# A change to a kernel

A Trainium2 kernel in Tile for eight cores. Each change is traced through the code before it is run; then its result is given, and at the end why.

## The inputs

From the reference program:

~~~python
kernel_name = 'mk_adaln_d1_jaxref_r4_0504c2'
~~~

The reference program's inputs, by name, type and shape, before any split over the cores:

~~~text
L0_attn_x: bfloat16 [2, 2048, 256]
L0_attn_w_attn: bfloat16 [256, 2056]
L0_attn_w_proj: bfloat16 [1024, 256]
L0_attn_ln_w: bfloat16 [64]
L0_ffn_Wr: bfloat16 [8, 256]
L0_ffn_W1: bfloat16 [8, 256, 1024]
L0_ffn_b1: bfloat16 [8, 1024]
L0_ffn_W2: bfloat16 [8, 1024, 256]
L0_ffn_b2: bfloat16 [8, 256]
L0_ffn_fw1: bfloat16 [256, 1024]
L0_ffn_fb1: bfloat16 [1024]
L0_ffn_fw2: bfloat16 [1024, 256]
L0_ffn_fb2: bfloat16 [256]
L0_c: bfloat16 [2, 256]
L0_wmod: bfloat16 [256, 1536]
~~~

## The kernel

This version passes the check below.

~~~python
import math
import numpy as np
import concourse.bass as bass
from concourse import mybir
from concourse.act_sets import SETS
from concourse.kernels.custom_comms.operand import DstId, remote_transfer
from concourse.libnrt import PhysicalAddress, get_dma_mask_from_physical, logical_to_physical_core_id
F32 = mybir.dt.float32
BF16 = mybir.dt.bfloat16
U32 = mybir.dt.uint32
ALU = mybir.AluOpType
ACTF = mybir.ActivationFunctionType
AX = mybir.AxisListType
T = 2048
D = 256
NC4 = 4
E = 8
I = 1024
SLOT = 64
BIG = 1000.0
def input_shard_spec():
    return {"L0_attn_x": ("core_a", None, None), "L0_c": ("core_a", None)}
def _bf16(a):
    import ml_dtypes
    return np.asarray(a, dtype=np.float32).astype(ml_dtypes.bfloat16)
def _rope_tables():
    d = 64
    div = (2.0 * np.pi / float(T) ** (np.arange(0, d, 2, dtype=np.float32) / d)).astype(np.float32)
    ang = np.arange(T, dtype=np.float32)[:, None] * div[None, :]
    sin = np.repeat(np.sin(ang), 2, axis=-1).astype(np.float32)
    cos = np.repeat(np.cos(ang), 2, axis=-1).astype(np.float32)
    sgn = np.where(np.arange(d) % 2 == 0, -1.0, 1.0)
    cosT = np.concatenate([cos.T, cos.T], 0)
    sinT = np.concatenate([(sin * sgn).T, (sin * sgn).T], 0)
    return cosT, sinT
def _mean_free_basis():
    n = 64
    u = np.zeros((n, n))
    for k in range(1, n):
        u[k] = math.sqrt(2.0 / n) * np.cos(math.pi * (np.arange(n) + 0.5) * k / n)
    return u
NARMS = 512
LN_EXP_SET = next(i for i, s in enumerate(SETS) if s.name == "natural_log_exp_and_others")
def group_writes(arm):
    me, first = arm.logical, arm.logical - arm.logical % 4
    src = arm.pa.phys
    taken, res = 0, []
    for t in range(first, first + 4):
        dst = logical_to_physical_core_id(t, arm.node_id_4, trn_type="TRN2")
        free = get_dma_mask_from_physical(src, dst) & ~taken
        mine = [e for e in range(16) if free >> e & 1][:4]
        assert len(mine) == 4, (me, t, free)
        mask = sum(1 << e for e in mine)
        taken |= mask
        res.append((t, PhysicalAddress.from_phys(dst), mask))
    return res
def kernel(tc, ins, outs):
    nc = tc.nc
    out = outs[0]
    x = ins["L0_attn_x"]
    w_attn, w_proj, ln_w = ins["L0_attn_w_attn"], ins["L0_attn_w_proj"], ins["L0_attn_ln_w"]
    Wr, W1, b1, W2, b2 = (ins["L0_ffn_" + k] for k in ("Wr", "W1", "b1", "W2", "b2"))
    c_in, wmod = ins["L0_c"], ins["L0_wmod"]
    group = [list(range(8))]
    pid = nc.sync.partition_id()
    j = pid % 4
    cosT, sinT = _rope_tables()
    cos_d = nc.inline_tensor(_bf16(cosT), name="cosT")
    sin_d = nc.inline_tensor(_bf16(sinT), name="sinT")
    U = _mean_free_basis()
    ublk = np.zeros((128, 128))
    ublk[:64, :64] = U.T
    ublk[64:, 64:] = U.T
    ub_d = nc.inline_tensor(_bf16(ublk), name="ublk")
    ident_d = nc.inline_tensor(_bf16(np.eye(128)), name="identb")
    tri = np.triu(np.ones((128, 128)))
    stri = np.triu(np.ones((128, 128)), 1)
    ohead = np.zeros((128, 128))
    ohead[:64, :64] = 1
    ohead[64:, 64:] = 1
    cb_d = nc.inline_tensor(_bf16(np.concatenate([stri, ohead], 1)), name="cbf")
    sqs = np.full((128, 1), 0.125)
    sqs[0] = sqs[64] = math.sqrt(1e-9) * (1 + 1e-6)
    cf = np.concatenate([np.eye(128), tri, np.ones((128, 128)), np.tile(np.arange(64.0), (128, 1))], 1).astype(np.float32)
    smalls = np.concatenate([sqs, np.full((128, 1), 1e-5), np.full((128, 1), math.e), np.full((128, 1), -0.5)], 1).astype(np.float32)
    sm_d = nc.inline_tensor(smalls, name="smalls")
    cf_d = nc.inline_tensor(cf, name="cf32")
    NCF = cf.shape[1]
    from contextlib import ExitStack
    with ExitStack() as st:
        const = st.enter_context(tc.tile_pool(name="const", bufs=1))
        wk = st.enter_context(tc.tile_pool(name="wk", bufs=2))
        sm = st.enter_context(tc.tile_pool(name="sm", bufs=4))
        pS = st.enter_context(tc.tile_pool(name="pS", bufs=4, space=bass.MemoryType.PSUM))
        pacc = st.enter_context(tc.tile_pool(name="pacc", bufs=2, space=bass.MemoryType.PSUM))
        pm_ = st.enter_context(tc.tile_pool(name="pm", bufs=2, space=bass.MemoryType.PSUM))
        att = ExitStack()
        apool = att.enter_context(tc.tile_pool(name="apool", bufs=5))
        ap1 = att.enter_context(tc.tile_pool(name="ap1", bufs=1))
        def sbank():
            return pS.tile([128, 512], F32, name="sb", tag="sb")
        def yacc(cols=512):
            return pacc.tile([128, cols], F32, name="yacc", tag="yacc")
        def acc(cols=512, dt=F32):
            return pm_.tile([128, cols], dt, name="acc", tag="acc")
        nc.scalar.add_instruction(mybir.InstLoadActFuncSet(act_func_set_id=LN_EXP_SET, name=nc.get_next_instruction_name(), ins=[], outs=[]))
        cfs = const.tile([128, NCF], F32, name="cfs")
        smc = const.tile([128, 4], F32, name="smc")
        cbs = const.tile([128, 256], BF16, name="cbs")
        identb = const.tile([128, 128], BF16, name="identb_s")
        ubs = const.tile([128, 128], BF16, name="ubs")
        cT = const.tile([128, 2], BF16, name="cT")
        wmod_s = ap1.tile([128, 2, 1536], BF16, name="wmod_s")
        xs = ap1.tile([128, 16, D], BF16, name="xs")
        wqk = ap1.tile([128, 2, 6, 64], BF16, name="wqk")
        wsw = ap1.tile([128, 2, 6, 64], BF16, name="wsw")
        wv0 = ap1.tile([128, 2, 128], BF16, name="wv0")
        wv = ap1.tile([128, 2, 130], BF16, name="wv")
        coss = ap1.tile([128, T], BF16, name="coss")
        sins = ap1.tile([128, T], BF16, name="sins")
        wp0 = ap1.tile([128, 4, 2, D], BF16, name="wp0")
        wpp = const.tile([128, 8, D], BF16, name="wpp")
        lnw = const.tile([128, 1], F32, name="lnw")
        lnwb = const.tile([128, 1], BF16, name="lnwb")
        xown = const.tile([128, 4, D], BF16, name="xown")
        wr0 = const.tile([8, D], BF16, name="wr0")
        b2s = const.tile([8, D], BF16, name="b2s")
        b1b = const.tile([64, 128], BF16, name="b1b")
        b1s = const.tile([128, E, 8], F32, name="b1s")
        w1s = const.tile([128, E, 2, I], BF16, name="w1s")
        w2s = const.tile([128, E, 8, D], BF16, name="w2s")
        xr = x[0].rearrange("(n p) d -> p n d", p=128)
        wmr = wmod.rearrange("(k p) n -> p k n", p=128)
        war = w_attn.rearrange("(k p) n -> p k n", p=128)
        nc.sync.dma_start(out=xs[:, 0:4, :], in_=xr[:, 0:4, :])
        nc.scalar.dma_start(out=cT[:], in_=c_in[0].rearrange("(k p) -> p k", p=128))
        nc.scalar.dma_start(out=wmod_s[:, :, 0:512], in_=wmr[:, :, 0:512])
        nc.scalar.dma_start(out=ubs[:], in_=ub_d[:, :])
        nc.sync.dma_start(out=smc[:], in_=sm_d[:, :])
        nc.sync.dma_start(out=identb[:], in_=ident_d[:, :])
        nc.sync.dma_start(out=wqk[:, :, 4:6, :].rearrange("p k h d -> p k (h d)"), in_=war[:, :, bass.ds(j * 128 + 1024, 128)])
        for kt in range(2):
            for a in range(2):
                nc.sync.dma_start(out=wqk[:, kt, 2 * a:2 * a + 2, :],
                                  in_=war[:, kt, bass.ds(j * 256, 256)].rearrange("p (v a d) -> p a v d", v=2, a=2)[:, a])
        nc.sync.dma_start(out=wv0[:], in_=war[:, :, bass.ds(j * 128 + 1536, 128)])
        nc.sync.dma_start(out=wv[:, :, 128:130], in_=war[:, :, bass.ds(j * 2 + 2048, 2)])
        nc.sync.dma_start(out=coss[:, 0:1024], in_=cos_d[:, 0:1024])
        nc.sync.dma_start(out=sins[:, 0:1024], in_=sin_d[:, 0:1024])
        nc.sync.dma_start(out=xs[:, 4:8, :], in_=xr[:, 4:8, :])
        nc.sync.dma_start(out=cfs[:], in_=cf_d[:, :])
        nc.sync.dma_start(out=cbs[:], in_=cb_d[:, :])
        nc.sync.dma_start(out=wmod_s[:, :, 512:1536], in_=wmr[:, :, 512:1536])
        nc.sync.dma_start(out=xs[:, 8:12, :], in_=xr[:, 8:12, :])
        nc.sync.dma_start(out=coss[:, 1024:2048], in_=cos_d[:, 1024:2048])
        nc.sync.dma_start(out=sins[:, 1024:2048], in_=sin_d[:, 1024:2048])
        nc.sync.dma_start(out=xs[:, 12:16, :], in_=xr[:, 12:16, :])
        for s in range(2):
            nc.sync.dma_start(out=lnwb[64 * s:64 * s + 64, :], in_=ln_w.rearrange("(p o) -> p o", o=1))
        for s in range(4):
            src = w_proj[s * 256:s * 256 + 256, :].rearrange("(v q d) n -> v d q n", v=2, q=2)
            for v in range(2):
                nc.sync.dma_start(out=wp0[64 * v:64 * v + 64, s, :, :], in_=src[v])
        xown_r = x[0].rearrange("(c q) d -> q c d", q=512)
        nc.sync.dma_start(out=xown[:], in_=xown_r[bass.ds(j * 128, 128), :, :])
        nc.sync.dma_start(out=wr0[:], in_=Wr[:, :])
        nc.sync.dma_start(out=b2s[:], in_=b2[:, :])
        nc.sync.dma_start(out=b1b[:], in_=b1.rearrange("e (m p) -> (e m) p", p=128))
        for e in range(E):
            nc.sync.dma_start(out=w1s[:, e, :, :], in_=W1[e].rearrange("(k p) n -> p k n", p=128))
            nc.sync.dma_start(out=w2s[:, e, :, :], in_=W2[e].rearrange("(m p) n -> p m n", p=128))
        ident_f = cfs[:, 0:128]
        tri_f = cfs[:, 128:256]
        ones_f = cfs[:, 256:384]
        iota64 = cfs[:, 384:448]
        sqscale = smc[:, 0:1]
        eps5 = smc[:, 1:2]
        euler = smc[:, 2:3]
        mhalf = smc[:, 3:4]
        stri_b = cbs[:, 0:128]
        ohead_b = cbs[:, 128:256]
        sg = const.tile([128, 2], F32, name="sg")
        sil = const.tile([128, 2], BF16, name="sil")
        silb = ap1.tile([128, 2, 128], BF16, name="silb")
        nc.scalar.activation(sg[:], cT[:], ACTF.Exp, scale=-1.0)
        nc.vector.tensor_scalar_add(sg[:], sg[:], 1.0)
        nc.vector.reciprocal(sg[:], sg[:])
        nc.vector.tensor_mul(sil[:], sg[:], cT[:])
        nc.vector.tensor_copy(silb[:], sil[:].unsqueeze(2).broadcast_to([128, 2, 128]))
        modc = const.tile([128, 8], F32, name="modc")
        gates = const.tile([128, 2, D], F32, name="gates")
        def mod_half(hf):
            pm = acc(4)
            for i in range(4):
                m = 6 * hf + i
                for kt in range(2):
                    nc.tensor.matmul(pm[:, i:i + 1], lhsT=wmod_s[:, kt, m * 128:(m + 1) * 128], rhs=sil[:, kt:kt + 1],
                                     start=(kt == 0), stop=(kt == 1))
            nc.vector.tensor_copy(modc[:, 4 * hf:4 * hf + 2], pm[:, 0:2])
            nc.vector.tensor_scalar_add(modc[:, 4 * hf + 2:4 * hf + 4], pm[:, 2:4], 1.0)
        def gate_rows():
            for i, m in enumerate((2, 5)):
                pg = acc(D)
                for kt in range(2):
                    nc.tensor.matmul(pg[:], lhsT=silb[:, kt, :], rhs=wmod_s[:, kt, m * D:(m + 1) * D],
                                     start=(kt == 0), stop=(kt == 1))
                yield
                sgn = wk.tile([128, D], F32, name="sgn")
                gv = gates[:, i, :]
                nc.vector.tensor_copy(gv, pg[:])
                nc.vector.tensor_scalar(sgn[:], gv, 0.0, 2.0, ALU.is_ge, ALU.mult)
                nc.vector.scalar_tensor_tensor(gv, gv, -1.0, gv, ALU.mult, ALU.max)
                nc.vector.tensor_scalar_max(gv, gv, 0.25)
                nc.vector.scalar_tensor_tensor(gv, sgn[:], -1.0, gv, ALU.add, ALU.mult)
                load["D"] += 1500
                yield
        wvT = ap1.tile([128, 256], BF16, name="wvT")
        def qkv_weights():
            nc.gpsimd.tensor_copy(wsw[:, :, :, 0::2], wqk[:, :, :, 1::2])
            nc.gpsimd.tensor_copy(wsw[:, :, :, 1::2], wqk[:, :, :, 0::2])
            pt = acc(256, BF16)
            for kt in range(2):
                nc.tensor.transpose(pt[:, kt * 128:kt * 128 + 128], wv0[:, kt, :], identb[:])
            nc.vector.tensor_copy(wvT[:], pt[:])
            pv = acc(256)
            for kt in range(2):
                nc.tensor.matmul(pv[:, kt * 128:kt * 128 + 128], lhsT=wvT[:, kt * 128:kt * 128 + 128], rhs=ubs[:], start=True, stop=True)
            nc.vector.tensor_copy(wv[:, :, 0:128], pv[:].rearrange("p (k n) -> p k n", k=2))
        hT = ap1.tile([128, 2, T], BF16, name="hT")
        qT = ap1.tile([128, 3, T], BF16, name="qT")
        vs = ap1.tile([128, 16, 2, 64], BF16, name="vs")
        run = const.tile([128, 2], F32, name="run")
        nc.vector.memset(run[:], 0.0)
        load = {"A": 0.0, "D": 0.0, "P": 0.0}
        def ln_qkv(c):
            mv = sm.tile([128, 4, 2], F32, name="mv")
            for i in range(4):
                if i % 2 == 0:
                    yield
                bs = sm.tile([128, 6], F32, name="bs")
                nc.vector.bn_stats(bs[:], xs[:, 4 * c + i, :])
                nc.vector.bn_aggr(mv[:, i, :], bs[:])
                load["D"] += 410
                if i % 2:
                    yield
            yield
            rs = sm.tile([128, 4], F32, name="rs")
            nc.scalar.activation(rs[:], mv[:, :, 1], ACTF.Ln, bias=eps5)
            nc.scalar.activation(rs[:], rs[:], ACTF.Exp, scale=-0.5)
            load["A"] += 300
            yield
            xn = wk.tile([128, 4, D], BF16, name="xn")
            for i in range(4):
                if i % 2 == 0:
                    yield
                nc.vector.tensor_scalar(xn[:, i, :], xs[:, 4 * c + i, :], mv[:, i, 0:1], rs[:, i:i + 1], ALU.subtract, ALU.mult)
                load["D"] += 256
                if i % 2:
                    yield
            yield
            yield
            pt = acc(1024, BF16)
            for kt in range(2):
                for i in range(4):
                    nc.tensor.transpose(pt[:, kt * 512 + i * 128:kt * 512 + i * 128 + 128], xn[:, i, kt * 128:kt * 128 + 128], identb[:])
            yield
            for kt in range(2):
                nc.scalar.activation(hT[:, kt, c * 512:c * 512 + 512], pt[:, kt * 512:kt * 512 + 512], ACTF.Identity,
                                     bias=modc[:, kt:kt + 1], scale=modc[:, 2 + kt:3 + kt])
                load["A"] += 664
            yield
            yield
            yield
            cs = slice(c * 512, c * 512 + 512)
            pz = acc(8)
            pzr = pz[:].rearrange("p (i n) -> p i n", i=4)
            for i in range(4):
                for kt in range(2):
                    lh = hT[:, kt, c * 512 + i * 128:c * 512 + i * 128 + 128]
                    nc.tensor.matmul(pzr[:, i, :], lhsT=lh, rhs=wv[:, kt, 128:130], start=(kt == 0), stop=(kt == 1))
            yield
            z = sm.tile([128, 4, 2], F32, name="z")
            az = sm.tile([128, 4, 2], F32, name="az")
            lg = sm.tile([128, 8, 2], F32, name="lg")
            nc.vector.tensor_scalar_add(z[:], pzr[:, :, :], 6.906768)
            nc.vector.scalar_tensor_tensor(az[:], z[:], -1.0, z[:], ALU.mult, ALU.max)
            yield
            late = []
            for m in (2, 0, 1):
                pq = [acc(), acc()]
                for w_i, w in ((1, wsw), (0, wqk)):
                    for kt in range(2):
                        nc.tensor.matmul(pq[w_i][:], lhsT=w[:, kt, 2 * m:2 * m + 2, :].rearrange("p h d -> p (h d)"),
                                         rhs=hT[:, kt, cs], start=(kt == 0), stop=(kt == 1))
                yield
                if m == 2:
                    nc.scalar.activation(az[:], az[:], ACTF.Exp, scale=-1.0)
                    nc.scalar.activation(az[:], az[:], ACTF.Ln, bias=1.0)
                    load["A"] += 200
                t2 = wk.tile([128, 512], BF16, name="t2")
                m1 = wk.tile([128, 512], BF16, name="m1")
                nc.scalar.copy(t2[:], pq[1][:])
                nc.vector.tensor_mul(m1[:], pq[0][:], coss[:, cs])
                nc.gpsimd.tensor_mul(t2[:], t2[:], sins[:, cs])
                load["A"] += 478
                load["D"] += 602 + 335
                load["P"] += 1107
                for m_, m1_, t2_ in late:
                    nc.vector.tensor_add(qT[:, m_, cs], m1_[:], t2_[:])
                late = [(m, m1, t2)]
                yield
                if m == 2:
                    yield
                    nc.vector.scalar_tensor_tensor(lg[:, 0:4, :], z[:], 0.0, az[:], ALU.min, ALU.subtract)
                    nc.vector.tensor_copy(lg[:, 4, :], run[:])
                    for i in range(3):
                        nc.vector.tensor_add(lg[:, 5 + i, :], lg[:, 4 + i, :], lg[:, i, :])
                    nc.vector.tensor_add(run[:], lg[:, 7, :], lg[:, 3, :])
                    load["D"] += 450
                    yield
            pv, pG = acc(), acc(8)
            pvr = pv[:].rearrange("p (i n) -> p i n", i=4)
            nc.tensor.matmul(pG[:], lhsT=tri_f, rhs=lg[:, 0:4, :].rearrange("p a b -> p (a b)"), start=True, stop=False)
            nc.tensor.matmul(pG[:], lhsT=ones_f, rhs=lg[:, 4:8, :].rearrange("p a b -> p (a b)"), start=False, stop=True)
            for i in range(4):
                for kt in range(2):
                    lh = hT[:, kt, c * 512 + i * 128:c * 512 + i * 128 + 128]
                    nc.tensor.matmul(pvr[:, i, :], lhsT=lh, rhs=wv[:, kt, 0:128], start=(kt == 0), stop=(kt == 1))
            yield
            wdec = sm.tile([128, 4, 2], F32, name="wdec")
            nc.scalar.activation(wdec[:].rearrange("p a b -> p (a b)"), pG[:], ACTF.Exp, scale=-1.0)
            load["A"] += 100
            for m_, m1_, t2_ in late:
                nc.vector.tensor_add(qT[:, m_, cs], m1_[:], t2_[:])
            for i in range(4):
                nc.vector.tensor_mul(vs[:, 4 * c + i, :, :], pvr[:, i, :].rearrange("p (v d) -> p v d", v=2),
                                     wdec[:, i, :].unsqueeze(2).broadcast_to([128, 2, 64]))
            nc.vector.tensor_copy(vs[:, 4 * c:4 * c + 4, :, 0], wdec[:])
            load["D"] += 900
            yield
        yrecv = [const.tile([128, 4, 2, 128], BF16, name=f"yrecv{c}") for c in range(4)]
        sq_n = [0]
        ysends = {}
        def s_mm(c, p, si):
            off = max(0, si - 4 * c) * 128
            pss = [sbank(), sbank()]
            for h in range(2):
                hp = slice(64 * h, 64 * h + 64)
                nc.tensor.matmul(pss[h][:, off:], lhsT=qT[hp, 2, si * 128:si * 128 + 128],
                                 rhs=qT[hp, p, c * 512 + off:c * 512 + 512], start=True, stop=True)
            return c, p, si, off, pss, apool.tile([128, 2, 512], BF16, name="at", bufs=8)
        def squares(unit):
            c, p, si, off, pss, at = unit
            f = (512 - off) / 512
            for h in range(2):
                low = max(load.values()) - 2000
                for k in load:
                    load[k] = max(load[k], low)
                if load["A"] + 478 * f <= load["D"] + 598 * f:
                    nc.scalar.activation(at[:, h, off:], pss[h][:, off:], ACTF.Square)
                    load["A"] += 50 + 428 * f
                else:
                    s0 = apool.tile([128, 512], BF16, name="s0", bufs=4)
                    nc.vector.tensor_copy(s0[:, off:], pss[h][:, off:])
                    load["D"] += 65 + 533 * f
                    if load["P"] + 1107 * f < load["D"] + 335 * f + 1200:
                        nc.gpsimd.tensor_mul(at[:, h, off:], s0[:, off:], s0[:, off:])
                        load["P"] += 89 + 1018 * f
                    else:
                        nc.vector.tensor_mul(at[:, h, off:], s0[:, off:], s0[:, off:])
                        load["D"] += 65 + 270 * f
            if si >= 4 * c:
                nc.gpsimd.affine_select(at[:, :, off:off + 128], at[:, :, off:off + 128], pattern=[[0, 2], [1, 128]],
                                        compare_op=ALU.is_ge, fill=0.0, base=0, channel_multiplier=-1)
                load["P"] += 351
        acs, sent, step_no = {}, {}, [0]
        def av(unit):
            c, p, si, off, _, at = unit
            first, last = si == 4 * c, si == (4 * c - 1 if c else 3)
            if first:
                acs[c, p] = yacc()
            for h in range(2):
                nc.tensor.matmul(acs[c, p][64 * h:64 * h + 64, off:], lhsT=vs[:, si, h, :], rhs=at[:, h, off:],
                                 start=first, stop=last, skip_group_check=True)
            return last
        def norm(cc, c, p):
            yield
            if p == 0:
                ysends[c] = apool.tile([128, 4, 2, 128], BF16, name="ysend", bufs=2)
            ysend, ac = ysends[c], acs[c, p]
            sq = wk.tile([128, 512], BF16, name="sq")
            nc.scalar.activation(sq[:], ac[:], ACTF.Square, scale=sqscale)
            load["A"] += 571
            yield
            pV = acc()
            nc.tensor.matmul(pV[:], lhsT=ohead_b, rhs=sq[:], start=True, stop=True)
            yield
            r = wk.tile([128, 512], F32, name="r")
            nc.scalar.activation(r[:], pV[:], ACTF.Ln)
            nc.scalar.activation(r[:], r[:], ACTF.Exp, scale=-0.5)
            load["A"] += 998
            yield
            yield
            nc.vector.tensor_mul(ysend[:, 0:4, p, :], ac[:].rearrange("p (s t) -> p s t", s=4), r[:].rearrange("p (s t) -> p s t", s=4))
            load["D"] += 602
            yield
            if p == 1:
                yield
                yield
                yield
                exchange(cc, c)
                sent[c] = step_no[0]
                yield
        def exchange(cc, c):
            ysend, recv = ysends[c], cc.sems[c]
            for arm in tc.SwitchCoreId([mybir.EngineType.Pool], n=NARMS):
                cc.remote_dma_fused([
                    remote_transfer(
                        dst_ids=[DstId(rid=pa.rid, pnc=pa.pnc)], dma_engine_mask=mask, remote_sem=recv.sem,
                        src=ysend[:, t % 4, :, :], dst=yrecv[c][:, arm.logical % 4, :, :])
                    for t, pa, mask in group_writes(arm)
                ])
            cc.wait_inc(recv, 16, acquire=[yrecv[c][:]])
        def proj_weights():
            yield
            nc.vector.tensor_copy(lnw[:], lnwb[:])
            ul = ap1.tile([128, 128], BF16, name="ul")
            nc.vector.tensor_scalar_mul(ul[:], ubs[:], lnw[:])
            yield
            for sp in range(0, 8, 2):
                pws = [acc(D), acc(D)]
                for i in range(2):
                    nc.tensor.matmul(pws[i][:], lhsT=ul[:], rhs=wp0[:, sp // 2, i, :], start=True, stop=True)
                yield
                for i in range(2):
                    nc.vector.tensor_mul(wpp[:, sp + i, :], pws[i][:], gates[:, 0, :])
                load["D"] += 670
                yield
        wrT = const.tile([128, 2, 8], F32, name="wrT")
        b2g = const.tile([8, D], BF16, name="b2g")
        def router_weights():
            pr, pb = acc(16, BF16), acc(64, BF16)
            for kt in range(2):
                nc.tensor.transpose(pr[:, kt * 8:kt * 8 + 8], wr0[:, kt * 128:kt * 128 + 128], identb[0:8, 0:8])
            nc.tensor.transpose(pb[:], b1b[:], identb[0:64, 0:64])
            yield
            nc.vector.tensor_copy(wrT[:].rearrange("p a b -> p (a b)"), pr[:])
            nc.vector.tensor_mul(b2g[:], b2s[:], gates[0:8, 1, :])
            nc.vector.tensor_copy(b1s[:].rearrange("p a b -> p (a b)"), pb[:])
            yield
        x1 = const.tile([128, 4, D], F32, name="x1")
        xg = const.tile([128, 2, E, 4, SLOT], BF16, name="xg")
        selw = const.tile([128, 4, E, SLOT], BF16, name="selw")
        wtT = const.tile([8, 4, 128], BF16, name="wtT")
        def token_tile(c):
            pp = acc(D)
            for sp in range(8):
                nc.tensor.matmul(pp[:], lhsT=yrecv[c][:, sp // 2, sp % 2, :], rhs=wpp[:, sp, :], start=(sp == 0), stop=(sp == 7))
            yield
            nc.vector.tensor_add(x1[:, c, :], pp[:], xown[:, c, :])
            bs = sm.tile([128, 6], F32, name="bs")
            mv = sm.tile([128, 2], F32, name="mv2")
            nc.vector.bn_stats(bs[:], x1[:, c, :])
            nc.vector.bn_aggr(mv[:], bs[:])
            load["D"] += 750
            yield
            yield
            rs = sm.tile([128, 1], F32, name="rs2")
            if c < 3:
                nc.scalar.activation(rs[:], mv[:, 1:2], ACTF.Ln, bias=eps5)
                nc.scalar.activation(rs[:], rs[:], ACTF.Exp, scale=-0.5)
            else:
                nc.gpsimd.tensor_scalar_add(rs[:], mv[:, 1:2], 1e-5)
                nc.gpsimd.tensor_tensor(rs[:], rs[:], mhalf, ALU.pow)
                load["P"] += 700
            yield
            yield
            xnf = wk.tile([128, D], F32, name="xnf")
            xnb = wk.tile([128, D], BF16, name="xnb")
            nc.vector.tensor_scalar(xnf[:], x1[:, c, :], mv[:, 0:1], rs[:], ALU.subtract, ALU.mult)
            nc.vector.tensor_copy(xnb[:], xnf[:])
            load["D"] += 530
            yield
            pt = acc(256)
            for kt in range(2):
                nc.tensor.transpose(pt[:, kt * 128:kt * 128 + 128], xnf[:, kt * 128:kt * 128 + 128], ident_f)
            yield
            h2T = wk.tile([128, 2, 128], F32, name="h2T")
            for kt in range(2):
                nc.vector.tensor_scalar(h2T[:, kt, :], pt[:, kt * 128:kt * 128 + 128], modc[:, 6 + kt:7 + kt], modc[:, 4 + kt:5 + kt], ALU.mult, ALU.add)
            load["D"] += 640
            yield
            pl = acc(8)
            for kt in range(2):
                nc.tensor.matmul(pl[:], lhsT=h2T[:, kt, :], rhs=wrT[:, kt, :], start=(kt == 0), stop=(kt == 1))
            yield
            lgt = sm.tile([128, 8], F32, name="lgt")
            nc.vector.tensor_copy(lgt[:], pl[:])
            top = sm.tile([128, 8], F32, name="top")
            idx = sm.tile([128, 8], U32, name="idx")
            idf = sm.tile([128, 2], F32, name="idf")
            nc.vector.max(top[:], lgt[:])
            nc.vector.max_index(idx[:], top[:], lgt[:])
            nc.vector.tensor_copy(idf[:], idx[:, 0:2])
            oh = sm.tile([128, 2, 8], F32, name="oh")
            for i in range(2):
                nc.vector.tensor_scalar(oh[:, i, :], iota64[:, 0:8], idf[:, i:i + 1], None, ALU.is_equal)
            w12 = sm.tile([128, 2], F32, name="w12")
            ex = sm.tile([128, 1], F32, name="ex")
            nc.vector.tensor_sub(ex[:], top[:, 1:2], top[:, 0:1])
            if c < 3:
                nc.scalar.activation(ex[:], ex[:], ACTF.Exp)
            else:
                nc.gpsimd.tensor_tensor(ex[:], euler, ex[:], ALU.pow)
            load["D"] += 550
            yield
            yield
            nc.vector.tensor_scalar_add(w12[:, 0:1], ex[:], 1.0)
            nc.vector.reciprocal(w12[:, 0:1], w12[:, 0:1])
            nc.vector.tensor_mul(w12[:, 1:2], ex[:], w12[:, 0:1])
            match = sm.tile([128, 8], BF16, name="match")
            nc.vector.tensor_add(match[:], oh[:, 0, :], oh[:, 1, :])
            wt = sm.tile([128, 8], F32, name="wt")
            nc.vector.tensor_scalar_mul(wt[:], oh[:, 0, :], w12[:, 0:1])
            nc.vector.scalar_tensor_tensor(wt[:], oh[:, 1, :], w12[:, 1:2], wt[:], ALU.mult, ALU.add)
            load["D"] += 550
            yield
            pos = acc(8)
            nc.tensor.matmul(pos[:], lhsT=stri_b, rhs=match[:], start=True, stop=True)
            yield
            slot = sm.tile([128, 8], F32, name="slot")
            nc.vector.tensor_scalar(slot[:], match[:], -BIG, BIG, ALU.mult, ALU.add)
            nc.vector.tensor_add(slot[:], slot[:], pos[:])
            sel = wk.tile([128, E, SLOT], BF16, name="sel")
            nc.vector.tensor_tensor(sel[:], iota64.unsqueeze(1).broadcast_to([128, E, SLOT]),
                                    slot[:].unsqueeze(2).broadcast_to([128, E, SLOT]), ALU.is_equal)
            nc.vector.tensor_mul(selw[:, c, :, :], sel[:], wt[:].unsqueeze(2).broadcast_to([128, E, SLOT]))
            wtb = sm.tile([128, 8], BF16, name="wtb")
            nc.vector.tensor_copy(wtb[:], wt[:])
            load["D"] += 1420
            yield
            pw = acc(128, BF16)
            nc.tensor.transpose(pw[0:8, :], wtb[:], identb[:])
            yield
            nc.vector.tensor_copy(wtT[:, c, :], pw[0:8, :])
            yield
            pgx = [acc(512), acc(512)]
            for kt in range(2):
                nc.tensor.matmul(pgx[kt][:], lhsT=xnb[:, kt * 128:kt * 128 + 128], rhs=sel[:].rearrange("p e s -> p (e s)"), start=True, stop=True)
            yield
            for kt in range(2):
                src = pgx[kt][:].rearrange("p (e s) -> p e s", e=E)
                if kt:
                    nc.scalar.activation(xg[:, kt, :, c, :], src, ACTF.Identity, bias=modc[:, 4 + kt:5 + kt], scale=modc[:, 6 + kt:7 + kt])
                else:
                    nc.vector.tensor_scalar(xg[:, kt, :, c, :], src, modc[:, 6 + kt:7 + kt], modc[:, 4 + kt:5 + kt], ALU.mult, ALU.add)
            load["D"] += 719
            load["A"] += 664
            yield
        def sel_transposes(ct):
            for eh in range(2):
                pst = sbank()
                for e in range(4 * eh, 4 * eh + 4):
                    for tau in range(2):
                        nc.tensor.matmul(pst[64 * tau:64 * tau + 64, e % 4 * 128:e % 4 * 128 + 128], lhsT=selw[:, 2 * ct + tau, e, :], rhs=identb[:],
                                         start=True, stop=True)
                nc.vector.tensor_copy(swT[:, ct, 4 * eh:4 * eh + 4, :].rearrange("p e t -> p (e t)"), pst[:])
        def expert1(e, ct):
            phs = [sbank(), sbank()]
            for hm in range(2):
                for m in range(4):
                    for kt in range(2):
                        nc.tensor.matmul(phs[hm][:, m * 128:m * 128 + 128], lhsT=w1s[:, e, kt, (4 * hm + m) * 128:(4 * hm + m) * 128 + 128],
                                         rhs=xg[:, kt, e, 2 * ct:2 * ct + 2, :].rearrange("p i s -> p (i s)"), start=(kt == 0), stop=(kt == 1))
            return phs
        def gelus(e, ct, phs):
            hb = moe.tile([128, 4, 128], F32, name="hb", bufs=3)
            nc.vector.tensor_add(hb[:], phs[0][:].rearrange("p (m s) -> p m s", m=4),
                                 b1s[:, e, 0:4].unsqueeze(2).broadcast_to([128, 4, 128]))
            nc.scalar.activation(gT[:, e, 0:4, ct * 128:ct * 128 + 128], hb[:], ACTF.Gelu)
            for m in range(4, 8):
                nc.scalar.activation(gT[:, e, m, ct * 128:ct * 128 + 128], phs[1][:, m * 128 - 512:m * 128 - 384], ACTF.Gelu, bias=b1s[:, e, m:m + 1])
        def expert2(e, ct):
            py = yacc(D)
            for m in range(8):
                nc.tensor.matmul(py[:], lhsT=gT[:, e, m, ct * 128:ct * 128 + 128], rhs=w2s[:, e, m, :], start=(m == 0), stop=(m == 7))
            return py
        def combine_start(ct):
            pcs = [acc(D) for _ in range(2)]
            for tau in range(2):
                nc.tensor.matmul(pcs[tau][:], lhsT=wtT[:, 2 * ct + tau, :], rhs=b2g[:], start=True, stop=False)
            return pcs
        def combine_add(ct, e, pcs):
            for tau in range(2):
                hp = slice(64 * tau, 64 * tau + 64)
                nc.tensor.matmul(pcs[tau][:], lhsT=swT[hp, ct, e, :], rhs=Y[hp, e, ct, :], start=False, stop=(e == E - 1))
        def combine_end(ct, pcs):
            for tau in range(2):
                nc.vector.tensor_add(obuf[:, 2 * ct + tau, :], pcs[tau][:], x1[:, 2 * ct + tau, :])
        def send_out(ct):
            with tc.collective(replica_groups=group, shared_outs=[every[ct][:]], sems=1) as cc:
                (recv,) = cc.sems
                inc = cc.remote_dma_broadcast_einops(every[ct][:], obuf[:, 2 * ct:2 * ct + 2, :], remote_sem=recv, repeat="R p c d -> S p R c d")
                cc.wait_inc(recv, inc, acquire=[every[ct][:]])
            for b in range(2):
                for k in range(2):
                    t0 = 512 * (2 * ct + k)
                    nc.sync.dma_start(out=out[b, t0:t0 + 512, :].rearrange("(j p) d -> p j d", p=128), in_=every[ct][:, 4 * b:4 * b + 4, k, :])
        def pump(g):
            return next(g, 0) is None and (next(g, 0) is None)
        def drain(*gens):
            gens = list(gens)
            while gens:
                gens = [g for g in gens if pump(g)]
        ET = mybir.EngineType
        order = {ET.PE, ET.Activation, ET.DVE, ET.Pool}
        with tc.manual_schedule(engines=order):
            mod_half(0)
            qkv_weights()
            g0, g1 = ln_qkv(0), ln_qkv(1)
            for _ in range(4):
                pump(g0)
            while pump(g0):
                pump(g1)
            drain(g1)
            mod_half(1)
        with tc.collective(replica_groups=group, shared_outs=[y[:] for y in yrecv], sems=4, alternate_barrier_sems=True) as cc:
            with tc.manual_schedule(engines=order):
                lnq = {2: ln_qkv(2), 3: ln_qkv(3)}
                bg = [(None, lnq[2]), (None, gate_rows()), (None, lnq[3]), (None, proj_weights()), (None, router_weights()),
                      (0, token_tile(0)), (1, token_tile(1)), (2, token_tile(2))]
                units = [(c, p, si) for c in range(NC4) for p in range(2) for si in list(range(4 * c, 4 * c + 4)) + list(range(4 * c))]
                pending, norms = [], []
                def ready(item):
                    need = item[0]
                    return need is None or (need in sent and step_no[0] >= sent[need] + 8)
                def finish(unit):
                    if av(unit):
                        norms.append(norm(cc, unit[0], unit[1]))
                for g in range(0, len(units), 2):
                    c = units[g][0]
                    while any(item[1] is lnq.get(c) for item in bg):
                        if not pump(bg[0][1]):
                            bg.pop(0)
                    cur = [s_mm(*u) for u in units[g:g + 2]]
                    pending.append(cur)
                    if len(pending) > 2:
                        for u in pending.pop(0):
                            finish(u)
                    for u in cur:
                        step_no[0] += 1
                        now = norms[:1] + [item[1] for item in bg[:1] if ready(item)]
                        live = [w for w in now if next(w, 0) is None]
                        squares(u)
                        live = [w for w in live if next(w, 0) is None]
                        for w in now:
                            if w not in live:
                                if w in norms:
                                    norms.remove(w)
                                else:
                                    bg.pop(0)
                for cur in pending:
                    for u in cur:
                        finish(u)
                drain(*norms)
                for item in bg:
                    drain(item[1])
        att.close()
        moe = st.enter_context(tc.tile_pool(name="moe", bufs=1, reuse_waits="tile"))
        swT = moe.tile([128, 2, E, 128], BF16, name="swT")
        gT = moe.tile([128, E, 8, 256], BF16, name="gT")
        Y = moe.tile([128, E, 2, D], BF16, name="Y")
        obuf = moe.tile([128, 4, D], BF16, name="obuf")
        every = moe.tile([128, 8, 2, D], BF16, name="every0"), moe.tile([128, 8, 2, D], BF16, name="every1")
        with tc.manual_schedule(engines=order):
            tt3 = token_tile(3)
            todo = [(ct, e) for ct in range(2) for e in range(E)]
            pcs = None
            sel_transposes(0)
            for n in range(len(todo) + 1):
                if n < len(todo):
                    ct, e = todo[n]
                    if n == E:
                        drain(tt3)
                        sel_transposes(1)
                    phs = expert1(e, ct)
                if n:
                    ct2, e2 = todo[n - 1]
                    py = expert2(e2, ct2)
                if n < len(todo):
                    gelus(e, ct, phs)
                if n:
                    nc.vector.tensor_mul(Y[:, e2, ct2, :], py[:], gates[:, 1, :])
                    if ct2 == 0 and e2 == E - 1:
                        pcs = combine_start(0)
                        for e_ in range(E):
                            combine_add(0, e_, pcs)
                        combine_end(0, pcs)
                        send_out(0)
                        pcs = combine_start(1)
                    elif ct2 == 1 and e2:
                        combine_add(1, e2 - 1, pcs)
                if 2 <= n < E:
                    pump(tt3)
                    pump(tt3)
            combine_add(1, E - 1, pcs)
            combine_end(1, pcs)
            send_out(1)
~~~

## The check

Each version is built for the chip and then run in the instruction-level simulator with its race detector on. The run must end, and the outputs must be finite and agree with the reference within bounds. A version can fail by a data race, a semaphore race, a deadlock, NaN or inf, wrong values, a read of memory that it has not written, or a refusal by the build. The simulator fills memory that was never written with NaN and refuses most reads of bytes that still belong to an earlier tile. Tile gives a tile its slot at its first write; tiles of one tag take their slots in the order in which the code first writes them, while other ready work may be reordered; a deadlock over slots is found when the kernel is built.

## Change 1, to the kernel above

~~~diff
--- before.py
+++ after.py
@@ -81,7 +81,7 @@
     cb_d = nc.inline_tensor(_bf16(np.concatenate([stri, ohead], 1)), name="cbf")
     sqs = np.full((128, 1), 0.125)
     sqs[0] = sqs[64] = math.sqrt(1e-9) * (1 + 1e-6)
-    cf = np.concatenate([np.eye(128), tri, np.ones((128, 128)), np.tile(np.arange(64.0), (128, 1))], 1).astype(np.float32)
+    cf = np.concatenate([np.eye(128), tri, np.ones((128, 128)), np.tile(np.arange(64.0), (128, 1)), np.tile(BIG + np.arange(64.0), (128, 1))], 1).astype(np.float32)
     smalls = np.concatenate([sqs, np.full((128, 1), 1e-5), np.full((128, 1), math.e), np.full((128, 1), -0.5)], 1).astype(np.float32)
     sm_d = nc.inline_tensor(smalls, name="smalls")
     cf_d = nc.inline_tensor(cf, name="cf32")
@@ -173,6 +173,7 @@
         tri_f = cfs[:, 128:256]
         ones_f = cfs[:, 256:384]
         iota64 = cfs[:, 384:448]
+        iota_b = cfs[:, 448:512]
         sqscale = smc[:, 0:1]
         eps5 = smc[:, 1:2]
         euler = smc[:, 2:3]
@@ -233,31 +234,26 @@
         nc.vector.memset(run[:], 0.0)
         load = {"A": 0.0, "D": 0.0, "P": 0.0}
         def ln_qkv(c):
+            yield
             mv = sm.tile([128, 4, 2], F32, name="mv")
+            bs = sm.tile([128, 4, 6], F32, name="bs")
             for i in range(4):
-                if i % 2 == 0:
-                    yield
-                bs = sm.tile([128, 6], F32, name="bs")
-                nc.vector.bn_stats(bs[:], xs[:, 4 * c + i, :])
-                nc.vector.bn_aggr(mv[:, i, :], bs[:])
-                load["D"] += 410
-                if i % 2:
-                    yield
+                nc.vector.bn_stats(bs[:, i, :], xs[:, 4 * c + i, :])
+            for i in range(4):
+                nc.vector.bn_aggr(mv[:, i, :], bs[:, i, :])
+            load["D"] += 1640
+            yield
             yield
             rs = sm.tile([128, 4], F32, name="rs")
             nc.scalar.activation(rs[:], mv[:, :, 1], ACTF.Ln, bias=eps5)
             nc.scalar.activation(rs[:], rs[:], ACTF.Exp, scale=-0.5)
             load["A"] += 300
             yield
+            yield
             xn = wk.tile([128, 4, D], BF16, name="xn")
             for i in range(4):
-                if i % 2 == 0:
-                    yield
                 nc.vector.tensor_scalar(xn[:, i, :], xs[:, 4 * c + i, :], mv[:, i, 0:1], rs[:, i:i + 1], ALU.subtract, ALU.mult)
-                load["D"] += 256
-                if i % 2:
-                    yield
-            yield
+            load["D"] += 1024
             yield
             pt = acc(1024, BF16)
             for kt in range(2):
@@ -268,8 +264,6 @@
                 nc.scalar.activation(hT[:, kt, c * 512:c * 512 + 512], pt[:, kt * 512:kt * 512 + 512], ACTF.Identity,
                                      bias=modc[:, kt:kt + 1], scale=modc[:, 2 + kt:3 + kt])
                 load["A"] += 664
-            yield
-            yield
             yield
             cs = slice(c * 512, c * 512 + 512)
             pz = acc(8)
@@ -308,16 +302,14 @@
                 for m_, m1_, t2_ in late:
                     nc.vector.tensor_add(qT[:, m_, cs], m1_[:], t2_[:])
                 late = [(m, m1, t2)]
-                yield
-                if m == 2:
-                    yield
+                if m == 0:
                     nc.vector.scalar_tensor_tensor(lg[:, 0:4, :], z[:], 0.0, az[:], ALU.min, ALU.subtract)
                     nc.vector.tensor_copy(lg[:, 4, :], run[:])
                     for i in range(3):
                         nc.vector.tensor_add(lg[:, 5 + i, :], lg[:, 4 + i, :], lg[:, i, :])
                     nc.vector.tensor_add(run[:], lg[:, 7, :], lg[:, 3, :])
                     load["D"] += 450
-                    yield
+                yield
             pv, pG = acc(), acc(8)
             pvr = pv[:].rearrange("p (i n) -> p i n", i=4)
             nc.tensor.matmul(pG[:], lhsT=tri_f, rhs=lg[:, 0:4, :].rearrange("p a b -> p (a b)"), start=True, stop=False)
@@ -406,8 +398,6 @@
             yield
             if p == 1:
                 yield
-                yield
-                yield
                 exchange(cc, c)
                 sent[c] = step_no[0]
                 yield
@@ -458,23 +448,25 @@
                 nc.tensor.matmul(pp[:], lhsT=yrecv[c][:, sp // 2, sp % 2, :], rhs=wpp[:, sp, :], start=(sp == 0), stop=(sp == 7))
             yield
             nc.vector.tensor_add(x1[:, c, :], pp[:], xown[:, c, :])
-            bs = sm.tile([128, 6], F32, name="bs")
+            bs = sm.tile([128, 6], F32, name="bs2")
             mv = sm.tile([128, 2], F32, name="mv2")
             nc.vector.bn_stats(bs[:], x1[:, c, :])
             nc.vector.bn_aggr(mv[:], bs[:])
-            load["D"] += 750
-            yield
-            yield
             rs = sm.tile([128, 1], F32, name="rs2")
+            load["D"] += 1000
             if c < 3:
+                yield
+                yield
                 nc.scalar.activation(rs[:], mv[:, 1:2], ACTF.Ln, bias=eps5)
                 nc.scalar.activation(rs[:], rs[:], ACTF.Exp, scale=-0.5)
+                load["A"] += 200
+                yield
+                yield
             else:
                 nc.gpsimd.tensor_scalar_add(rs[:], mv[:, 1:2], 1e-5)
                 nc.gpsimd.tensor_tensor(rs[:], rs[:], mhalf, ALU.pow)
-                load["P"] += 700
-            yield
-            yield
+                yield
+                yield
             xnf = wk.tile([128, D], F32, name="xnf")
             xnb = wk.tile([128, D], BF16, name="xnb")
             nc.vector.tensor_scalar(xnf[:], x1[:, c, :], mv[:, 0:1], rs[:], ALU.subtract, ALU.mult)
@@ -498,13 +490,8 @@
             nc.vector.tensor_copy(lgt[:], pl[:])
             top = sm.tile([128, 8], F32, name="top")
             idx = sm.tile([128, 8], U32, name="idx")
-            idf = sm.tile([128, 2], F32, name="idf")
             nc.vector.max(top[:], lgt[:])
             nc.vector.max_index(idx[:], top[:], lgt[:])
-            nc.vector.tensor_copy(idf[:], idx[:, 0:2])
-            oh = sm.tile([128, 2, 8], F32, name="oh")
-            for i in range(2):
-                nc.vector.tensor_scalar(oh[:, i, :], iota64[:, 0:8], idf[:, i:i + 1], None, ALU.is_equal)
             w12 = sm.tile([128, 2], F32, name="w12")
             ex = sm.tile([128, 1], F32, name="ex")
             nc.vector.tensor_sub(ex[:], top[:, 1:2], top[:, 0:1])
@@ -512,49 +499,45 @@
                 nc.scalar.activation(ex[:], ex[:], ACTF.Exp)
             else:
                 nc.gpsimd.tensor_tensor(ex[:], euler, ex[:], ALU.pow)
-            load["D"] += 550
-            yield
-            yield
+            oh = sm.tile([128, 2, 8], F32, name="oh")
+            nc.vector.tensor_tensor(oh[:], iota64[:, 0:8].unsqueeze(1).broadcast_to([128, 2, 8]),
+                                    idx[:, 0:2].unsqueeze(2).broadcast_to([128, 2, 8]), ALU.is_equal)
+            match = sm.tile([128, 8], BF16, name="match")
+            nc.vector.tensor_add(match[:], oh[:, 0, :], oh[:, 1, :])
+            load["D"] += 900
+            yield
+            pos = acc(8)
+            nc.tensor.matmul(pos[:], lhsT=stri_b, rhs=match[:], start=True, stop=True)
+            yield
+            slot = sm.tile([128, 8], F32, name="slot")
+            nc.vector.scalar_tensor_tensor(slot[:], match[:], BIG, pos[:], ALU.mult, ALU.add)
+            sel = wk.tile([128, E, SLOT], BF16, name="sel")
             nc.vector.tensor_scalar_add(w12[:, 0:1], ex[:], 1.0)
+            nc.vector.tensor_tensor(sel[:], iota_b.unsqueeze(1).broadcast_to([128, E, SLOT]),
+                                    slot[:].unsqueeze(2).broadcast_to([128, E, SLOT]), ALU.is_equal)
             nc.vector.reciprocal(w12[:, 0:1], w12[:, 0:1])
             nc.vector.tensor_mul(w12[:, 1:2], ex[:], w12[:, 0:1])
-            match = sm.tile([128, 8], BF16, name="match")
-            nc.vector.tensor_add(match[:], oh[:, 0, :], oh[:, 1, :])
-            wt = sm.tile([128, 8], F32, name="wt")
-            nc.vector.tensor_scalar_mul(wt[:], oh[:, 0, :], w12[:, 0:1])
-            nc.vector.scalar_tensor_tensor(wt[:], oh[:, 1, :], w12[:, 1:2], wt[:], ALU.mult, ALU.add)
-            load["D"] += 550
-            yield
-            pos = acc(8)
-            nc.tensor.matmul(pos[:], lhsT=stri_b, rhs=match[:], start=True, stop=True)
-            yield
-            slot = sm.tile([128, 8], F32, name="slot")
-            nc.vector.tensor_scalar(slot[:], match[:], -BIG, BIG, ALU.mult, ALU.add)
-            nc.vector.tensor_add(slot[:], slot[:], pos[:])
-            sel = wk.tile([128, E, SLOT], BF16, name="sel")
-            nc.vector.tensor_tensor(sel[:], iota64.unsqueeze(1).broadcast_to([128, E, SLOT]),
-                                    slot[:].unsqueeze(2).broadcast_to([128, E, SLOT]), ALU.is_equal)
-            nc.vector.tensor_mul(selw[:, c, :, :], sel[:], wt[:].unsqueeze(2).broadcast_to([128, E, SLOT]))
+            ohw = sm.tile([128, 2, 8], F32, name="ohw")
+            nc.vector.tensor_mul(ohw[:], oh[:], w12[:].unsqueeze(2).broadcast_to([128, 2, 8]))
             wtb = sm.tile([128, 8], BF16, name="wtb")
-            nc.vector.tensor_copy(wtb[:], wt[:])
-            load["D"] += 1420
+            nc.vector.tensor_add(wtb[:], ohw[:, 0, :], ohw[:, 1, :])
+            load["D"] += 1600
             yield
             pw = acc(128, BF16)
+            pgx = [acc(512), sbank()]
             nc.tensor.transpose(pw[0:8, :], wtb[:], identb[:])
+            for kt in range(2):
+                nc.tensor.matmul(pgx[kt][:], lhsT=xnb[:, kt * 128:kt * 128 + 128], rhs=sel[:].rearrange("p e s -> p (e s)"), start=True, stop=True)
             yield
             nc.vector.tensor_copy(wtT[:, c, :], pw[0:8, :])
-            yield
-            pgx = [acc(512), acc(512)]
-            for kt in range(2):
-                nc.tensor.matmul(pgx[kt][:], lhsT=xnb[:, kt * 128:kt * 128 + 128], rhs=sel[:].rearrange("p e s -> p (e s)"), start=True, stop=True)
-            yield
             for kt in range(2):
                 src = pgx[kt][:].rearrange("p (e s) -> p e s", e=E)
                 if kt:
                     nc.scalar.activation(xg[:, kt, :, c, :], src, ACTF.Identity, bias=modc[:, 4 + kt:5 + kt], scale=modc[:, 6 + kt:7 + kt])
                 else:
                     nc.vector.tensor_scalar(xg[:, kt, :, c, :], src, modc[:, 6 + kt:7 + kt], modc[:, 4 + kt:5 + kt], ALU.mult, ALU.add)
-            load["D"] += 719
+            nc.vector.tensor_mul(selw[:, c, :, :], sel[:], wtb[:].unsqueeze(2).broadcast_to([128, E, SLOT]))
+            load["D"] += 1500
             load["A"] += 664
             yield
         def sel_transposes(ct):
@@ -615,11 +598,13 @@
         ET = mybir.EngineType
         order = {ET.PE, ET.Activation, ET.DVE, ET.Pool}
         with tc.manual_schedule(engines=order):
+            g0, g1 = ln_qkv(0), ln_qkv(1)
+            for _ in range(3):
+                pump(g0)
             mod_half(0)
             qkv_weights()
-            g0, g1 = ln_qkv(0), ln_qkv(1)
-            for _ in range(4):
-                pump(g0)
+            pump(g0)
+            pump(g1)
             while pump(g0):
                 pump(g1)
             drain(g1)
@@ -627,42 +612,42 @@
         with tc.collective(replica_groups=group, shared_outs=[y[:] for y in yrecv], sems=4, alternate_barrier_sems=True) as cc:
             with tc.manual_schedule(engines=order):
                 lnq = {2: ln_qkv(2), 3: ln_qkv(3)}
-                bg = [(None, lnq[2]), (None, gate_rows()), (None, lnq[3]), (None, proj_weights()), (None, router_weights()),
+                bg = [(None, lnq[2]), (None, gate_rows()), (None, proj_weights()), (None, router_weights()), (None, lnq[3]),
                       (0, token_tile(0)), (1, token_tile(1)), (2, token_tile(2))]
                 units = [(c, p, si) for c in range(NC4) for p in range(2) for si in list(range(4 * c, 4 * c + 4)) + list(range(4 * c))]
-                pending, norms = [], []
+                pending, norms, active = [], [], []
                 def ready(item):
-                    need = item[0]
-                    return need is None or (need in sent and step_no[0] >= sent[need] + 8)
-                def finish(unit):
-                    if av(unit):
-                        norms.append(norm(cc, unit[0], unit[1]))
+                    return item[0] is None or (item[0] in sent and step_no[0] >= sent[item[0]] + 4)
                 for g in range(0, len(units), 2):
+                    step_no[0] += 1
                     c = units[g][0]
-                    while any(item[1] is lnq.get(c) for item in bg):
-                        if not pump(bg[0][1]):
-                            bg.pop(0)
+                    while lnq.get(c) in active:
+                        if not pump(lnq[c]):
+                            active.remove(lnq[c])
                     cur = [s_mm(*u) for u in units[g:g + 2]]
                     pending.append(cur)
+                    fresh = []
                     if len(pending) > 2:
                         for u in pending.pop(0):
-                            finish(u)
-                    for u in cur:
-                        step_no[0] += 1
-                        now = norms[:1] + [item[1] for item in bg[:1] if ready(item)]
-                        live = [w for w in now if next(w, 0) is None]
+                            if av(u):
+                                fresh.append(norm(cc, u[0], u[1]))
+                    while len(active) < 2 and bg and ready(bg[0]):
+                        active.append(bg.pop(0)[1])
+                    now = norms + active
+                    live = [w for w in now if next(w, 0) is None]
+                    for i, u in enumerate(cur):
                         squares(u)
-                        live = [w for w in live if next(w, 0) is None]
-                        for w in now:
-                            if w not in live:
-                                if w in norms:
-                                    norms.remove(w)
-                                else:
-                                    bg.pop(0)
+                        for w in list(live[i::2]):
+                            if next(w, 0) is not None:
+                                live.remove(w)
+                    norms = [w for w in norms if w not in now or w in live] + fresh
+                    active = [w for w in active if w in live]
                 for cur in pending:
                     for u in cur:
-                        finish(u)
+                        if av(u):
+                            norms.append(norm(cc, u[0], u[1]))
                 drain(*norms)
+                drain(*active)
                 for item in bg:
                     drain(item[1])
         att.close()
~~~

### Trace

1. The diff, in order.
 - `cf` gains 64 columns, `BIG + arange(64)`, and `iota_b = cfs[:, 448:512]`.
 - `ln_qkv`: `bs` becomes `[128,4,6]`, yields are dropped, and the `lg` work moves to `m == 0`.
 - `norm`: two yields fewer before `exchange`.
 - `token_tile`: `bs2`; one-hot compare, `slot`, `sel` and weights rewritten; `pgx = [acc(512), sbank()]` (tags `acc`, 2 banks, and `sb`, 4 banks).
 - First schedule block: `g0` is pumped before `mod_half(0)`.
 - Main loop: `step_no` counts groups; all norms plus two `active` generators run, where one norm and one item ran before.

2. Constants. `NCF = cf.shape[1]` becomes 512, so `cfs` and its DMA grow together, and `iota_b` is written by `cfs[:] <- cf_d`. A match gives `slot = 1000 + pos`, equal to `iota_b` at s = pos for pos < 64. A non-match gives pos ≤ 128, below 1000. The old result is kept. `scalar_tensor_tensor(slot, match, BIG, pos)` has one PSUM input, which the Trainium skill's PSUM page allows.

3. `idx[:, 0:2]` is a U32 stream compared with F32. VectorE computes in fp32 and converts integers, so values 0..7 are exact. `oh` and `match` keep their meaning. `wtb` is now rounded to bf16 before `selw`, which is bf16 anyway.

4. `lg` at `m == 0`: `az` is finished by the ACT `Exp`/`Ln` at `m == 2`, an earlier step, and `z` earlier still. `pG` reads `lg` later. `run` stays ordered: L2 ends in group 10, as counted below, before L3 starts.

5. Is `qT` for c = 3 ready if `lnq[3]` is not yet in `active`? The groups per c are 4, 8, 12, 16, so c = 2 starts at group 13 and c = 3 at group 25. Each live generator advances once in phase 1 and once in phase 2. Yields: `ln_qkv` 18, `gate_rows` 4, `proj_weights` 10, `router_weights` 2, `norm` 6 (p = 0) or 8 (p = 1), `token_tile` 14. All are even, so every generator ends in phase 1.
 - L2: groups 1–9, ends in 10. Gate: 1–2, ends in 3. Proj: 4–8, ends in 9. Router: 10, ends in 11.
 - L3 enters at 11, runs 11–19, ends in 20, before 25.
 The order of `bg` therefore supplies `qT` in time.

6. `yacc` (2 slots). The first `av` of (1,0) is in group 7 and needs (0,0) released by the `ysend` multiply, norm step 6. Norm(0,0) starts in group 5, so step 6 falls in phase 2 of group 7. Its `pV` matmul was issued in group 6, ahead of that `av` on PE, and the `s_mm` of group 7 also precedes it. The wait can be met.

7. `acc` has two slots, and generators now hold tiles across yields. Phase 1 runs `now` in order. Phase 2 runs `live[0::2]` after the first `squares` and `live[1::2]` after the second. With three live generators the order is w0, w1, w2, then w0, w2, then w1: the third reads before the second. Can a reader be queued ahead of the read that frees its producer's slot?

8. Group 6: [norm(0,0) step 3, L2 step 11, proj step 5]. PE writes `pV`, `pq[1]`, `pq[0]`, `pws[0]`, `pws[1]`. Phase 2 queues norm's ACT `Ln` first, which frees `pV` for `pq[0]`. Proj's DVE multiplies come before L2's DVE multiply, but `pq[1]` is read by `nc.scalar.copy(t2[:], pq[1][:])` on ACT. Nothing in front of that copy on ACT depends on proj, so it frees a slot for `pws[0]`, whose read frees one for `pws[1]`. This closes by the ACT copy. Group 8 has the same shape.

9. Group 18. Norm(0,1) starts at 7 and its step 8 (`exchange`) is in group 10, so `sent[0] = 10` and `token_tile(0)` is ready at 14. Its steps:
 - 14: `pp` matmul, then `x1`
 - 15: idle, then `rs`
 - 16: idle, then `xnf`
 - 17: `pt`, then `h2T`
 - 18: `pl`, then the routing step
 L3 from group 11 is at step 15 in group 18 (`pq` for m = 1), then step 16. (1,1) occupies groups 9–12 and its last `av` is in 14, so norm(1,1) starts at 15 and is at steps 7 and 8 in group 18, alive. `now = [norm(1,1), L3, T0]`, three live.

10. Phase 1 of group 18 on PE: `pq[1]`, then `pq[0]` take both `acc` slots; `pl` is a third `acc` tile and must wait. Earlier tiles are gone: `pt` was read at T0's step 8 in group 17, the previous `pq` pair at L3's step 14.
 Phase 2, i = 0: norm's exchange, then T0's routing step. DVE gets `nc.vector.tensor_copy(lgt[:], pl[:])`, then `max`, `tensor_sub(ex...)`. ACT gets, because c = 0 < 3, `nc.scalar.activation(ex[:], ex[:], ACTF.Exp)`.
 Phase 2, i = 1: L3's step 16 puts `nc.scalar.copy(t2[:], pq[1][:])` on ACT and `nc.vector.tensor_mul(m1[:], pq[0][:], ...)` on DVE.

11. Does the ACT copy save it, as in step 8? Here `Exp` on `ex` stands before the copy on ACT. `Exp` waits for `tensor_sub`, which waits for `lgt`, which waits for `pl`, which waits for a slot. One slot is freed by the copy behind `Exp`; the other by the DVE multiply behind the `lgt` copy. Both releases sit behind instructions that need the slot. The Trainium skill's TensorE page makes ScalarE and VectorE queues strict FIFO, so neither passes. The cycle needs ACT and DVE kept in written order, which `tc.manual_schedule(engines=order)` names for both; its body is not printed.

12. In the earlier loop a group ran `norms[:1]` and one background item, so `ln_qkv` and `token_tile` never overlapped. The new scheme creates this overlap.

13. `pgx[1]` as a fifth `sb` tile: its matmul waits for `squares` reads of banks whose `s_mm` came earlier on PE. That closes. The first block's early `g0` pumps only do statistics and `rs`, with `xs` and `smc` already loaded by DMA.

14. Weighing: values, new constants and `qT` timing hold. The `acc` slot cycle in group 18 does not depend on data and is fixed by step counts, so the forecast is a deadlock over PSUM slots, found when the kernel is built. The doubt left is whether the scheduler may move L3's ACT copy ahead of T0's `Exp`.

Verdict before the run: it deadlocks (chance of passing: 9 in 100).

### Result

The version deadlocked.

~~~text
concourse.bass_interp.DeadlockException: Deadlock detected!
Tile acc_1669 (needed by I-1670, InstMatmult from kernel.py::487) is waiting for a slot of tag 'acc' (without tag= or offset=, a tile's tag is its name) of pool 'pm' (bufs=2); all of that tag's slots are held by acc_1663, acc_1664.
If the tiles on a line above must be live at the same time, raise bufs= for their tag or give some of them another tag.
Core 0, ins I-1671, InstMatmult from kernel.py::487 deadlocked waiting for instruction I-1670, InstMatmult from kernel.py::487 to start in instruction I-1671
Core 0, ins I-2189, InstTensorCopy from kernel.py::490 deadlocked waiting for instruction I-1671, InstMatmult from kernel.py::487 to complete in instruction I-2189
Core 0, ins I-2192, InstMax from kernel.py::493 deadlocked waiting for instruction I-2189, InstTensorCopy from kernel.py::490 to complete in instruction I-2192
Core 0, ins I-2193, InstMaxIndex from kernel.py::494 deadlocked waiting for instruction I-2189, InstTensorCopy from kernel.py::490 to complete in instruction I-2193
Core 0, ins I-2193, InstMaxIndex from kernel.py::494 deadlocked waiting for instruction I-2192, InstMax from kernel.py::493 to complete in instruction I-2193
Core 0, ins I-2196, InstTensorTensor from kernel.py::497 deadlocked waiting for instruction I-2192, InstMax from kernel.py::493 to complete in instruction I-2196
Core 0, ins I-2196, InstTensorTensor from kernel.py::497 deadlocked waiting for instruction I-2193, InstMaxIndex from kernel.py::494 to start in instruction I-2196
Core 0, ins I-2197, InstActivation from kernel.py::499 deadlocked waiting for instruction I-2196, InstTensorTensor from kernel.py::497 to complete in instruction I-2197
Core 0, ins I-2199, InstTensorTensor from kernel.py::503 deadlocked waiting for instruction I-2193, InstMaxIndex from kernel.py::494 to complete in instruction I-2199
Core 0, ins I-2199, InstTensorTensor from kernel.py::503 deadlocked waiting for ins
~~~

## Trying a fix

Steps 9 to 11 found it: acc_1669 of I-1670 (line 487) is `pl`, acc_1663 and acc_1664 are the `pq` pair, I-2197 (line 499) is `Exp`. The line `for w in list(live[i::2]):` set it off; readers must follow phase 1's order. The message is cut.

~~~diff
--- before.py
+++ after.py
@@ -636,7 +636,9 @@
                     now = norms + active
                     live = [w for w in now if next(w, 0) is None]
+                    half = (len(live) + 1) // 2
+                    parts = (live[:half], live[half:])
                     for i, u in enumerate(cur):
                         squares(u)
-                        for w in list(live[i::2]):
+                        for w in parts[i]:
                             if next(w, 0) is not None:
                                 live.remove(w)
~~~

Every generator takes `acc` tiles in phase 1 and reads them in phase 2. With contiguous halves, both phases run in one order, so each slot's readers precede those of later tiles; L3's copy precedes `Exp`. In group 7 the norm that frees `yacc` still comes first. In the main loop `pgx[1]` waits only for `squares`. Remaining risks, hidden until now, are the mixed U32/F32 compare and a value or race fault that the deadlock masked; both seem small. Chance of passing: 85 in 100.

The patched version passed the check.

The pass confirms that putting phase 2 in the order of phase 1 cures the deadlock for the check, and brought to light no compare or race fault; the patched version was not run on a chip. The overlap of `ln_qkv` and `token_tile` stays. With three live generators the third now reads after the second `squares`, with the second generator's reads ahead of it.

## Why change 1 failed

The rule, from the code and the message: with two `acc` slots and written order per engine, when a new tile needs a slot and both are held, the reads of at least one of the two holders must not be queued behind an instruction that waits, directly or through others, for the new tile. Before the change, one norm and one background item were chosen at a time, and both passes went through them in the same order, which protected these lines.

On a chip. The build stops while the instructions are being ordered, so no program exists and nothing reaches a chip.

The trace in hindsight. The forecast of a deadlock was right. Steps 9 to 11 decided it, and they hold; the pass of the patched version, which changes only the order of the phase 2 steps, bears them out. Step 13 is false in "only do statistics and `rs`": a `pump` is two `next` calls, so three pumps run six steps and also write `xn`, harmlessly. Step 12's "a group ran" is off too: the earlier loop chose `now` inside `for u in cur`, once per unit. Group 17, passed over, has the same three-live order, but nothing of the token tile stands on ACT ahead of the freeing copy. Steps 11 and 14 rested on the unprinted scheduler; the result settles that it does not save the order.

To carry over. When a change lets several generators share a PSUM tag under a manual schedule, list the writes and the reads in queue order for each group in which the generators together need more tiles than there are slots. Check that, for every tile that must wait, the reads of at least one tile holding a slot are not queued behind an instruction that depends on the waiting tile.
